# A change to a kernel

A Trainium2 kernel in Tile for eight cores. Each change is traced through the code before it is run; then its result is given, and at the end why.

## The inputs

From the reference program:

~~~python
kernel_name = 'mk_vit_tower_d1_tok_img1024_r4_26cbeb'
~~~

The reference program's inputs, by name, type and shape, before any split over the cores:

~~~text
x: bfloat16 [32, 3, 112, 112]
L0_tok_W: bfloat16 [256, 768]
L0_tok_b: bfloat16 [256]
L0_attn_w_attn: bfloat16 [256, 768]
L0_attn_w_proj: bfloat16 [256, 256]
L0_attn_lambda_q1: bfloat16 [8]
L0_attn_lambda_q2: bfloat16 [8]
L0_attn_lambda_k1: bfloat16 [8]
L0_attn_lambda_k2: bfloat16 [8]
L0_attn_gamma: bfloat16 [16]
L0_ffn_Wg: bfloat16 [16, 256]
L0_ffn_We_gate: bfloat16 [16, 128, 256]
L0_ffn_We_up: bfloat16 [16, 128, 256]
L0_ffn_We_down: bfloat16 [16, 256, 128]
L0_ffn_Ws_gate: bfloat16 [512, 256]
L0_ffn_Ws_up: bfloat16 [512, 256]
L0_ffn_Ws_down: bfloat16 [256, 512]
L0_ffn_Wsg: bfloat16 [1, 256]
~~~

## The kernel

This version passes the check below.

~~~python
from contextlib import ExitStack
import ml_dtypes
import numpy as np
import concourse.bass as bass
import concourse.tile as tile
from concourse import mybir
from concourse.kernels.custom_comms.mesh import tile_mesh_allgather_device
F32 = mybir.dt.float32
I32 = mybir.dt.int32
BF = mybir.dt.bfloat16
ACT = mybir.ActivationFunctionType
ALU = mybir.AluOpType
AX = mybir.AxisListType
PS = bass.MemoryType.PSUM
NEG = -1.0e30
LN_EPS = 1e-5
def input_shard_spec():
    return {"x": (("core_a", "core_b", "hbm"), None, None, None)}
def _tables():
    idn = np.eye(128, dtype=np.float32)
    hm = np.zeros((128, 4), np.float32)
    for p in range(128):
        hm[p, (p % 32) // 8] = 0.125
    i2 = np.zeros((128, 128), np.float32)
    mask_s = np.zeros((128, 49), np.float32)
    negi = np.zeros((128, 98), np.float32)
    mcols = np.zeros((128, 56), np.float32)
    esel = np.zeros((128, 4, 64), np.float32)
    for h in (0, 64):
        for t in range(49):
            i2[h + t, t] = 1.0
            i2[h + t, 64 + t] = 1.0
            mask_s[h + t, t + 1:] = NEG
            mcols[h + t, t + 1:49] = -NEG
            esel[h + 8 + t, :, t] = 1.0
        for cj in range(8):
            esel[h + cj, cj // 2, 0:49] = 1.0
    for i in range(2):
        for t in range(49):
            negi[64 * i + t, 49 * i + t] = -1.0
    ta = np.concatenate([idn, hm], axis=1)
    tb = np.concatenate([i2, mask_s, negi, mcols, esel.reshape(128, -1)], axis=1)
    return ta.astype(ml_dtypes.bfloat16), tb.astype(ml_dtypes.bfloat16)
RSEED = float(0x5F3759DF - (1 << 22))
def kernel(tc, ins, outs):
    nc = tc.nc
    out = outs[0]
    tab_a, tab_b = _tables()
    ta_d = nc.inline_tensor(tab_a, "tab_a")
    tb_d = nc.inline_tensor(tab_b, "tab_b")
    nosync = mybir.DependencyInfo(mybir.DependencyClass.NoSync, mybir.DependencyReason.DATA)
    with (
        tc.tile_pool(name="const", bufs=1) as cp,
        tc.tile_pool(name="wk", bufs=1) as wk,
        tc.tile_pool(name="rot", bufs=2) as rot,
        tc.tile_pool(name="hps", bufs=1, space=PS) as hps,
        tc.tile_pool(name="sps", bufs=2, space=PS) as sps,
        ExitStack() as scope,
    ):
        bps = scope.enter_context(tc.tile_pool(name="bps", bufs=2, space=PS))
        mps = []
        def big(name, dt=F32):
            n = 512 if dt == F32 else 1024
            return bps.tile([128, 2, n], dt, name=name, tag="big")
        def sm(name):
            return sps.tile([128, 512], F32, name=name, tag="sm")
        xin = cp.tile([84, 1792], BF, name="xin")
        xsrc = ins["x"].rearrange("b c (g y) w -> (b c g) (y w)", g=7)
        nc.sync.dma_start(out=xin[:, 0:896], in_=xsrc[:, 0:896])
        nc.sync.dma_start(out=xin[:, 896:1792], in_=xsrc[:, 896:1792])
        ta = cp.tile([128, 132], BF, name="ta")
        nc.scalar.dma_start(out=ta[:], in_=ta_d[:, :])
        idb = ta[:, 0:128]
        wt = cp.tile([128, 6, 256], BF, name="wt")
        nc.sync.dma_start_transpose(out=wt[:], in_=ins["L0_tok_W"][:, :])
        brow = cp.tile([1, 256], BF, name="brow")
        nc.scalar.dma_start(out=brow[:], in_=ins["L0_tok_b"][:].rearrange("(o d) -> o d", o=1))
        wqkv = cp.tile([128, 2, 768], BF, name="wqkv")
        nc.scalar.dma_start(out=wqkv[:], in_=ins["L0_attn_w_attn"].rearrange("(k p) n -> p k n", p=128))
        lv = cp.tile([128, 4, 8], BF, name="lv")
        for i, k in enumerate(("lambda_q1", "lambda_q2", "lambda_k1", "lambda_k2")):
            nc.gpsimd.dma_start(out=lv[:, i, :], in_=ins["L0_attn_" + k][:].rearrange("(o d) -> o d", o=1).to_broadcast([128, 8]))
        tb = cp.tile([128, tab_b.shape[1]], BF, name="tb")
        nc.gpsimd.dma_start(out=tb[:], in_=tb_d[:, :])
        i2 = tb[:, 0:128]
        mask_s = tb[:, 128:177]
        negi = tb[:, 177:275]
        mcols = tb[:, 275:331]
        esel = tb[:, 331:587].rearrange("p (c m) -> p c m", c=4)
        wproj = cp.tile([128, 2, 256], BF, name="wproj")
        wpv = ins["L0_attn_w_proj"].rearrange("(c r q) n -> c q r n", c=2, r=2)
        for c in range(2):
            nc.gpsimd.dma_start(out=wproj[64 * c:64 * c + 64], in_=wpv[c])
        gam = cp.tile([128, 1], BF, name="gam")
        with nc.allow_non_contiguous_dma(reason="16-value gamma and 256-value gate row"):
            nc.gpsimd.dma_start(out=gam[:, :], in_=ins["L0_attn_gamma"][:].rearrange("(o d u) -> o d u", o=1, u=1).to_broadcast([8, 16, 1]))
            wgt = cp.tile([128, 2, 32], BF, name="wgt")
            nc.gpsimd.dma_start(out=wgt[:, :, 16:17], in_=ins["L0_ffn_Wsg"].rearrange("o (k p) -> p k o", p=128))
        NE = 20
        wg = cp.tile([128, 2, NE * 128], BF, name="wg")
        wu = cp.tile([128, 2, NE * 128], BF, name="wu")
        wd = cp.tile([128, NE, 256], BF, name="wd")
        nc.sync.dma_start_transpose(out=wgt[:, :, 0:16], in_=ins["L0_ffn_Wg"][:, :])
        nc.sync.dma_start_transpose(out=wg[:, :, 2048:2560], in_=ins["L0_ffn_Ws_gate"][:, :])
        nc.sync.dma_start_transpose(out=wu[:, :, 2048:2560], in_=ins["L0_ffn_Ws_up"][:, :])
        nc.sync.dma_start_transpose(out=wd[:, 16:20, :], in_=ins["L0_ffn_Ws_down"][:, :])
        for q in range(4):
            e0 = 4 * q
            nc.sync.dma_start_transpose(out=wg[:, :, 512 * q:512 * q + 512], in_=ins["L0_ffn_We_gate"][e0:e0 + 4].rearrange("e h d -> (e h) d"))
            nc.sync.dma_start_transpose(out=wu[:, :, 512 * q:512 * q + 512], in_=ins["L0_ffn_We_up"][e0:e0 + 4].rearrange("e h d -> (e h) d"))
            nc.sync.dma_start_transpose(out=wd[:, e0:e0 + 4, :].rearrange("p e d -> p (e d)"), in_=ins["L0_ffn_We_down"][e0:e0 + 4].rearrange("e d h -> (e d) h"))
        nc.scalar.preload_act_table_set("natural_log_exp_and_others")
        warm = cp.tile([128, 512], BF, name="warm")
        nc.vector.memset(warm[:], 0.0)
        ones = cp.tile([1, 128], BF, name="ones")
        nc.vector.memset(ones[:], 1.0)
        epsb = cp.tile([128, 1], F32, name="epsb")
        nc.vector.memset(epsb[:, 0:1], LN_EPS)
        xh = wk.tile([128, 2, 4, 64], BF, name="xh")
        xl = wk.tile([128, 2, 4, 64], BF, name="xl")
        nc.gpsimd.memset(xh[:], 0.0)
        nc.gpsimd.memset(xl[:], 0.0)
        vaug = wk.tile([128, 2, 16, 32], F32, name="vaug")
        nc.gpsimd.memset(vaug[:], 0.0)
        nc.gpsimd.memset(vaug[:, :, :, 16:17], 1.0)
        msb = [wk.tile([128, 2, 130], BF, name=f"msb{u}") for u in range(4)]
        for m in msb:
            nc.gpsimd.memset(m[:], 0.0)
            nc.gpsimd.tensor_copy(m[:].rearrange("p r (h x) -> p r h x", x=65)[:, :, 0, 8:64], mcols.unsqueeze(1).to_broadcast([128, 2, 56]))
            nc.gpsimd.tensor_copy(m[:, :, 72:128], mcols.unsqueeze(1).to_broadcast([128, 2, 56]))
        sqs = [wk.tile([98, 8, 17], F32, name=f"sq{u}") for u in range(4)]
        for q_ in sqs:
            nc.gpsimd.memset(q_[:, :, 16:17], 8.0e-5)
        nwarm = [0]
        def warm_hb(n, p=1):
            for _ in range(n):
                nc.tensor.matmul(hb[p][:, 256:512], warm[:, 0:128], warm[:, 0:256], start=False, stop=True, skip_group_check=True)
        def keep_warm(n, dst=None):
            if dst is None:
                nwarm[0] += 1
                dst = big(f"wps{nwarm[0]}")[:, 0, :]
            for _ in range(n):
                nc.tensor.matmul(dst, warm[:, 0:128], warm[:, 0:dst.shape[-1]], start=True, stop=True, skip_group_check=True)
        with tc.manual_schedule(engines={mybir.EngineType.PE}):
            keep_warm(6)
            xps = [sps.tile([128, 1024], BF, name=f"xps{h}", tag="sm") for h in range(2)]
            xr = wk.tile([84, 7, 16, 16], BF, name="xr")
            xiv = xin[:].rearrange("p (y g w) -> p g y w", y=16, g=7)
            for h in range(2):
                xl_ = nc.vector.tensor_copy(xr[:, :, 8 * h:8 * h + 8, :], xiv[:, :, 8 * h:8 * h + 8, :])
            for h in range(2):
                for gx in range(7):
                    src = xr[:, gx, 8 * h:8 * h + 8, :].rearrange("p y w -> p (y w)")
                    nc.tensor.transpose(xps[h][:, 84 * gx:84 * gx + 84], src, idb[0:84, 0:84])
            keep_warm(2)
            pat = wk.tile([128, 2, 3, 4, 49], BF, name="pat")
            for p in range(2):
                for h in range(2):
                    for b in (2 * p, 2 * p + 1):
                        src = xps[h][:, 0:588].rearrange("p (x b c g) -> p b c g x", x=7, b=4, c=3)[:, b]
                        dst = pat[:, h, :, b].rearrange("p c (g x) -> p c g x", g=7)
                        if h == 0:
                            pc_ = nc.vector.tensor_copy(dst, src)
                        else:
                            nc.scalar.copy(dst, src)
            idf = cp.tile([128, 128], F32, name="idf")
            ic = nc.vector.tensor_copy(idf[:], idb)
            hmask = cp.tile([128, 4], F32, name="hmask")
            hc = nc.vector.tensor_copy(hmask[:], ta[:, 128:132])
            for x_ in (ic, hc):
                tc.add_manual_dep(x_.ins, pc_.ins.name, nosync, reason="after patches")
            hb = [hps.tile([128, 512], F32, name=f"hb{p}") for p in range(2)]
            for p in range(2):
                for h in range(2):
                    for c in range(3):
                        nc.tensor.matmul(hb[p][0:98, 0:256], pat[:, h, c, 2 * p:2 * p + 2, :].rearrange("q b t -> q (b t)"), wt[:, 2 * c + h, :],
                                         start=(h == 0 and c == 0), stop=False, skip_group_check=True)
                nc.tensor.matmul(hb[p][0:98, 0:256], ones[:, 0:98], brow[:], start=False, stop=True, skip_group_check=True)
            keep_warm(3)
        def rsqrt_col(v, scale, bias, nm):
            n = v.shape[0]
            hv = rot.tile([n, 1], F32, name=f"hv{nm}")
            nc.vector.tensor_scalar(hv[:], v, 0.5 * scale, 0.5 * bias, op0=ALU.mult, op1=ALU.add)
            y = rot.tile([n, 3], F32, name=f"ry{nm}")
            b = rot.tile([n, 2], F32, name=f"rb{nm}")
            nc.vector.tensor_scalar(y[:, 0:1].bitcast(I32), hv[:].bitcast(I32), -0.5, RSEED, op0=ALU.mult, op1=ALU.add)
            for i in range(2):
                yi = y[:, i:i + 1]
                nc.vector.tensor_scalar(b[:, i:i + 1], yi, yi, hv[:], op0=ALU.mult, op1=ALU.mult)
                nc.vector.scalar_tensor_tensor(y[:, i + 1:i + 2], b[:, i:i + 1], 1.5, yi, op0=ALU.subtract, op1=ALU.mult)
            return y[:, 2:3]
        exps = []
        lns = {}
        def ln_stats(nm, p, on_act):
            st = rot.tile([98, 6], F32, name=f"st{nm}{p}")
            nc.vector.bn_stats(st[:], hb[p][0:98, 0:256])
            mv = rot.tile([98, 2], F32, name=f"mv{nm}{p}")
            nc.vector.bn_aggr(mv[:], st[:])
            if on_act:
                lv_ = rot.tile([98, 2], F32, name=f"lv{nm}{p}")
                nc.scalar.activation(lv_[:, 0:1], mv[:, 1:2], ACT.Ln, bias=epsb[0:98, 0:1])
                exps.append(nc.scalar.activation(lv_[:, 1:2], lv_[:, 0:1], ACT.Exp, scale=-0.5))
                rs = lv_[:, 1:2]
            else:
                rs = rsqrt_col(mv[:, 1:2], 1.0, LN_EPS, f"{nm}{p}")
            lns[nm, p] = (mv, rs)
        def ln_apply(nm, p, act_halves):
            mv, rs = lns[nm, p]
            xn = wk.tile([98, 256], F32, name=f"xn{nm}{p}")
            if act_halves:
                nb = rot.tile([98, 1], F32, name=f"nb{nm}{p}")
                nc.vector.scalar_tensor_tensor(nb[:], mv[:, 0:1], -1.0, rs, op0=ALU.mult, op1=ALU.mult)
            for k in range(2):
                dst, src = xn[:, 128 * k:128 * k + 128], hb[p][0:98, 128 * k:128 * k + 128]
                if k in act_halves:
                    nc.scalar.activation(dst, src, ACT.Identity, bias=nb[:], scale=rs)
                else:
                    nc.vector.tensor_scalar(dst, src, mv[:, 0:1], rs, op0=ALU.subtract, op1=ALU.mult)
            return xn
        kt = [wk.tile([128, 2, 2, 64], F32, name=f"kt{p}") for p in range(2)]
        for k_ in kt:
            nc.gpsimd.memset(k_[:, :, :, 49:64], 0.0)
        qsb = [wk.tile([128, 2, 98], F32, name=f"qsb{p}") for p in range(2)]
        qbd = [wk.tile([128, 2, 4, 98], F32, name=f"qbd{p}") for p in range(2)]
        kbd = [wk.tile([128, 2, 4, 98], F32, name=f"kbd{p}") for p in range(2)]
        qks, vpss = [None] * 2, [None] * 2
        def ln_t(p, wu_):
            xn = ln_apply("a", p, (0, 1) if p else (1,))
            xt = sm(f"xt{p}")
            keep_warm(wu_, xt[:])
            for k in range(2):
                nc.tensor.transpose(xt[:, 98 * k:98 * k + 98], xn[:, 128 * k:128 * k + 128], idf[0:98, 0:98])
            sv = xt[:, 0:196].rearrange("q (k i t) -> q k i t", k=2, i=2)
            hv = xh[:, :, 2 * p:2 * p + 2, 0:49]
            nc.scalar.copy(hv, sv)
            nc.vector.tensor_tensor(xl[:, :, 2 * p:2 * p + 2, 0:49], sv, hv, op=ALU.subtract)
        def qk_mm(p, lo, wu_=0):
            if not lo:
                qks[p] = sm(f"qk{p}")
                keep_warm(wu_, qks[p][:])
            qkv = qks[p][:, 0:392].rearrange("q (z c t) -> q z c t", z=2, c=2)
            src = xl if lo else xh
            for z in (0, 1):
                for c in range(2):
                    for k in range(2):
                        nc.tensor.matmul(qkv[:, z, c], wqkv[:, k, 256 * z + 128 * c:256 * z + 128 * c + 128],
                                         src[:, k, 2 * p:2 * p + 2, 0:49], start=(not lo and k == 0 and z == 0 and c == 0), stop=lo, skip_group_check=True)
        def qk_out(p):
            qkv = qks[p][:, 0:392].rearrange("q (z c t) -> q z c t", z=2, c=2)
            nc.scalar.copy(kt[p][:, :, :, 0:49], qkv[:, 1].rearrange("q c (i t) -> q c i t", i=2))
            nc.scalar.copy(qsb[p][:], qkv[:, 0])
            for j in range(4):
                kd = kbd[p][:, :, j, :].rearrange("q c (i t) -> q c i t", i=2)
                if j == 2 and p == 0:
                    nc.scalar.mul(kd, kt[p][:, :, :, 0:49], hmask[:, j:j + 1])
                else:
                    nc.vector.tensor_scalar(kd, kt[p][:, :, :, 0:49], hmask[:, j:j + 1], None, op0=ALU.mult)
            for j in range(4):
                if j < 2 and p == 0:
                    nc.scalar.mul(qbd[p][:, :, j, :], qsb[p][:], hmask[:, j:j + 1])
                else:
                    nc.vector.tensor_scalar(qbd[p][:, :, j, :], qsb[p][:], hmask[:, j:j + 1], None, op0=ALU.mult)
        def v_mm(p, lo, wu_=0):
            if not lo:
                vpss[p] = sm(f"vps{p}")
                keep_warm(wu_, vpss[p][:])
            src = xl if lo else xh
            for k in range(2):
                nc.tensor.matmul(vpss[p][:, 0:256], src[:, k, 2 * p:2 * p + 2, :].rearrange("q i t -> q (i t)"),
                                 wqkv[:, k, 512:768], start=(not lo and k == 0), stop=lo, skip_group_check=True)
            if lo:
                nc.scalar.copy(vaug[:, p, :, 0:16], vpss[p][:, 0:256].rearrange("q (n d) -> q n d", d=16))
        nlam = cp.tile([128, 1], F32, name="nlam")
        gam4 = cp.tile([128, 1], F32, name="gam4")
        def consts(after):
            lp = cp.tile([128, 2, 8], F32, name="lp")
            a = nc.vector.tensor_tensor(lp[:], lv[:, 0:2, :], lv[:, 2:4, :], op=ALU.mult)
            g = nc.vector.tensor_scalar(gam4[:], gam[:], 3.2, None, op0=ALU.mult)
            for x in (a, g):
                tc.add_manual_dep(x.ins, after.ins.name, nosync, reason="late constants")
            ls = cp.tile([128, 2], F32, name="ls")
            nc.vector.tensor_reduce(ls[:], lp[:], axis=AX.X, op=ALU.add)
            le = cp.tile([128, 2], F32, name="le")
            exps.append(nc.scalar.activation(le[:], ls[:], ACT.Exp))
            nc.vector.tensor_scalar(nlam[:], le[:, 1:2], le[:, 0:1], 0.2, op0=ALU.subtract, op1=ALU.subtract)
        sts, pts, opss, o2s, maxs = {}, {}, {}, {}, {}
        sbs = {}
        def s_mask(u):
            sb = sbs[u] = big(f"sb{u}")
            for rl in range(2):
                nc.tensor.matmul(sb[:, rl, 0:392], i2[64 * rl:64 * rl + 49, :],
                                 mask_s[64 * rl:64 * rl + 49, :].unsqueeze(1).to_broadcast([49, 8, 49]),
                                 start=True, stop=False, skip_group_check=True)
        def s_mm(units):
            for c in range(2):
                for i in range(2):
                    for u in units:
                        p, rr = divmod(u, 2)
                        for rl in range(2):
                            r = 2 * rr + rl
                            nc.tensor.matmul(sbs[u][64 * i:64 * i + 49, rl, 196 * c:196 * c + 196],
                                             qsb[p][32 * r:32 * r + 32, c, 49 * i:49 * i + 49], kbd[p][32 * r:32 * r + 32, c, :, 49 * i:49 * i + 49],
                                             start=False, stop=True, skip_group_check=True)
            for u in units:
                maxs[u] = nc.vector.tensor_reduce(msb[u][:].rearrange("p r (h x) -> p r h x", x=65)[:, :, :, 0:8:2],
                                                  sbs[u][:, :, 0:392].rearrange("p r (q h s) -> p r h q s", h=2, s=49),
                                                  axis=AX.X, op=ALU.max)
        def t_mm(u):
            st = sts[u] = big(f"st{u}")
            p, rr = divmod(u, 2)
            for c in range(2):
                for i in range(2):
                    for rl in range(2):
                        r = 2 * rr + rl
                        nc.tensor.matmul(st[64 * i:64 * i + 64, rl, 196 * c:196 * c + 196],
                                         kt[p][32 * r:32 * r + 32, c, i, :], qbd[p][32 * r:32 * r + 32, c, :, 49 * i:49 * i + 49],
                                         start=(c == 0), stop=False, skip_group_check=True)
        mtss = {}
        def neg_max(u):
            mp = sm(f"mp{u}") if u < 2 else hb[u - 2][:, 256:512]
            for rl in range(2):
                for h in range(2):
                    nc.tensor.matmul(mp[64 * rl:64 * rl + 64, 98 * h:98 * h + 98], msb[u][:, rl, 64 * h:64 * h + 64], negi,
                                     start=(u < 2 and h == 0), stop=(h == 1), skip_group_check=True)
            mts = mtss[u] = rot.tile([128, 2, 2, 49], BF, name=f"mts{u}", tag="mts")
            nc.scalar.copy(mts[:].rearrange("p h i t -> p (h i t)"), mp[:, 0:196])
        def softmax_t(u):
            st, mts = sts[u], mtss[u]
            for q in range(4):
                for i in range(2):
                    for rl in range(2):
                        nc.tensor.matmul(st[64 * i:64 * i + 64, rl, 98 * q:98 * q + 98],
                                         esel[64 * rl:64 * rl + 64, q, :], mts[64 * rl:64 * rl + 64, :, i, :],
                                         start=False, stop=True, skip_group_check=True)
            pt = wk.tile([128, 2, 8, 49], F32, name=f"pt{u}")
            exps.append(nc.scalar.activation(pt[:].rearrange("p r h t -> p r (h t)"), st[:, :, 0:392], ACT.Exp))
            pts[u] = pt
        ots = {}
        def pv(u, warmups=0):
            p, rr = divmod(u, 2)
            pt = pts[u]
            if u >= 2:
                ob = big(f"ops{u}")
                ops = [ob[:, i, :] for i in range(2)]
            else:
                ops = [sm(f"ops{u}{i}")[:] for i in range(2)]
            keep_warm(warmups, ops[0])
            for rl in range(2):
                r = 2 * rr + rl
                for c in range(2):
                    for jj in range(2):
                        for i in range(2):
                            qd = 2 * c + jj
                            nc.tensor.matmul(ops[i][32 * qd:32 * qd + 32, 98 * rl:98 * rl + 98],
                                             vaug[64 * i:64 * i + 49, p, 8 * c + 2 * r + jj, :],
                                             pt[64 * i:64 * i + 49, rl, 4 * c + 2 * jj:4 * c + 2 * jj + 2, :],
                                             start=True, stop=True)
            opss[u] = ops
        def ot_copy(u):
            ops = opss[u]
            ot = ots[u] = wk.tile([128, 4, 2, 49], F32, name=f"ot{u}")
            for i in range(2):
                otc = nc.scalar.copy(ot[:, :, i, :], ops[i][:, 0:196].rearrange("q (m t) -> q m t", m=4))
            if u == 3:
                exps.append(otc)
        pst = {}
        rhs = [wk.tile([98, 2, 8], F32, name=f"rh{p}") for p in range(2)]
        def post_a(u):
            ot = ots[u]
            tps = sm(f"tps{u}")
            tq = tps[0:98, :].rearrange("t (a c r q) -> t a r c q", a=2, c=2, r=2)
            for rl in range(2):
                for a in range(2):
                    nc.tensor.transpose(tq[:, a, rl], ot[:, 2 * rl + a].rearrange("q i t -> q (i t)"), idf[:])
            tv = tps[0:98, :].rearrange("t (a n d) -> t a n d", a=2, n=8, d=32)
            rc = rot.tile([98, 2, 8], F32, name=f"rc{u}")
            nc.vector.reciprocal(rc[:], tv[:, :, :, 16])
            aa = rot.tile([98, 2, 8, 16], F32, name=f"aa{u}")
            nc.vector.tensor_tensor(aa[:], tv[:, :, :, 0:16], rc[:].unsqueeze(3).to_broadcast([98, 2, 8, 16]), op=ALU.mult)
            oo = rot.tile([98, 8, 16], F32, name=f"oo{u}")
            nc.vector.scalar_tensor_tensor(oo[:], aa[:, 1], nlam[0:98], aa[:, 0], op0=ALU.mult, op1=ALU.add)
            sq = sqs[u]
            if u == 0:
                nc.scalar.activation(sq[:, :, 0:16], oo[:], ACT.Square, scale=float(np.sqrt(0.5)))
            else:
                nc.vector.scalar_tensor_tensor(sq[:, :, 0:16], oo[:], 0.5, oo[:], op0=ALU.mult, op1=ALU.mult)
            hv = rhs[u // 2][:, u % 2]
            nc.vector.tensor_reduce(hv, sq[:], axis=AX.X, op=ALU.add)
            pst[u] = (oo, hv)
        def post_b_act(p):
            y = wk.tile([98, 2, 2, 8], F32, name=f"ya{p}")
            nc.scalar.activation(y[:, 0], rhs[p][:], ACT.Ln, scale=2.0)
            exps.append(nc.scalar.activation(y[:, 1], y[:, 0], ACT.Exp, scale=-0.5))
            for rr in (1, 0):
                o2_of(2 * p + rr, y[:, 1, rr])
        def o2_of(u, y):
            o2 = o2s[u] = rot.tile([98, 8, 16], F32, name=f"o2{u}")
            nc.vector.tensor_tensor(o2[:], pst[u][0][:], y.unsqueeze(2).to_broadcast([98, 8, 16]), op=ALU.mult)
        def post_b_pair(p):
            hv = rhs[p][:]
            y = wk.tile([98, 3, 2, 8], F32, name=f"yp{p}")
            g = wk.tile([98, 2, 2, 8], F32, name=f"yg{p}")
            b = wk.tile([98, 2, 2, 8], F32, name=f"yb{p}")
            nc.vector.tensor_scalar(y[:, 0].bitcast(I32), hv.bitcast(I32), -0.5, RSEED, op0=ALU.mult, op1=ALU.add)
            nc.vector.tensor_tensor(g[:, 0], hv, y[:, 0], op=ALU.mult)
            nc.vector.tensor_tensor(b[:, 0], g[:, 0], y[:, 0], op=ALU.mult)
            nc.vector.scalar_tensor_tensor(y[:, 1], b[:, 0], 1.5, y[:, 0], op0=ALU.subtract, op1=ALU.mult)
            nc.vector.scalar_tensor_tensor(g[:, 1], b[:, 0], 1.5, g[:, 0], op0=ALU.subtract, op1=ALU.mult)
            nc.vector.tensor_tensor(b[:, 1], g[:, 1], y[:, 1], op=ALU.mult)
            nc.vector.scalar_tensor_tensor(y[:, 2], b[:, 1], 1.5, y[:, 1], op0=ALU.subtract, op1=ALU.mult)
            for rr in range(2):
                o2_of(2 * p + rr, y[:, 2, rr])
        xos = {}
        def proj_t(u):
            op_ = sm(f"op{u}")
            nc.tensor.transpose(op_[:, 0:98], o2s[u][:].rearrange("t n d -> t (n d)"), idf[0:98, 0:98])
            xoh = rot.tile([128, 98], BF, name=f"xoh{u}")
            xol = rot.tile([128, 98], BF, name=f"xol{u}")
            nc.scalar.mul(xoh[:], op_[:, 0:98], gam4[:])
            nc.vector.scalar_tensor_tensor(xol[:], op_[:, 0:98], gam4[:], xoh[:], op0=ALU.mult, op1=ALU.subtract)
            xos[u] = (xoh, xol)
        def proj(u, part):
            p, rr = divmod(u, 2)
            nc.tensor.matmul(hb[p][0:98, 0:256], xos[u][part][:], wproj[:, rr, :], start=False, stop=True, skip_group_check=True)
        xb = [wk.tile([128, 2, 98], BF, name=f"xb{p}") for p in range(2)]
        xbl = [wk.tile([128, 2, 98], BF, name=f"xbl{p}") for p in range(2)]
        wr = [wk.tile([98, 17], BF, name=f"wr{p}") for p in range(2)]
        silus = []
        x2s, lgs = {}, {}
        xms = {}
        def ln2_n(p, on_act):
            ln_stats("b", p, on_act)
            xms[p] = ln_apply("b", p, ())
        def ln2_t(p):
            xm = xms[p]
            x2 = sm(f"x2{p}")
            for k in range(2):
                nc.tensor.transpose(x2[:, 98 * k:98 * k + 98], xm[:, 128 * k:128 * k + 128], idf[0:98, 0:98])
            sv = x2[:, 0:196].rearrange("q (k t) -> q k t", k=2)
            nc.scalar.copy(xb[p][:], sv)
            nc.vector.tensor_tensor(xbl[p][:], sv, xb[p][:], op=ALU.subtract)
        def router(p):
            lg = hb[p][:, 472:512]
            n = 0
            for src in (xb[p], xbl[p]):
                for k in range(2):
                    nc.tensor.matmul(lg[0:98, 0:17], src[:, k, :], wgt[:, k, 0:17], start=False, stop=True, skip_group_check=True)
                    n += 1
            ll = rot.tile([98, 16], F32, name=f"ll{p}")
            nc.vector.tensor_copy(ll[:], lg[0:98, 0:16])
            t8 = rot.tile([98, 8], F32, name=f"t8{p}")
            nc.vector.max(t8[:], ll[:])
            th = rot.tile([98, 2], F32, name=f"th{p}")
            nc.vector.tensor_tensor(th[:, 0:1], t8[:, 0:1], t8[:, 1:2], op=ALU.subtract)
            nc.vector.tensor_copy(th[:, 1:2], lg[0:98, 16:17])
            tt = rot.tile([98, 2], F32, name=f"tt{p}")
            silus.append(nc.scalar.activation(tt[:], th[:], ACT.Tanh, scale=0.5))
            w2 = rot.tile([98, 1], F32, name=f"w2{p}")
            nc.vector.tensor_scalar(w2[:], tt[:, 0:1], -0.5, 0.5, op0=ALU.mult, op1=ALU.add)
            nc.vector.tensor_scalar(wr[p][:, 16:17], tt[:, 1:2], 0.5, 0.5, op0=ALU.mult, op1=ALU.add)
            nc.vector.memset(t8[:, 2:8], 3.0e38)
            ml = rot.tile([98, 16], F32, name=f"ml{p}")
            nc.vector.match_replace(out=ml[:], in_to_replace=t8[:], in_values=ll[:], imm_value=-3.0e38)
            sel = rot.tile([98, 16], F32, name=f"sel{p}")
            nc.vector.tensor_tensor(sel[:], ml[:], ll[:], op=ALU.not_equal)
            eq = rot.tile([98, 16], F32, name=f"eq{p}")
            nc.vector.tensor_scalar(eq[:], ll[:], t8[:, 0:1], tt[:, 0:1], op0=ALU.is_equal, op1=ALU.mult)
            nc.vector.scalar_tensor_tensor(wr[p][:, 0:16], eq[:], w2[:], sel[:], op0=ALU.add, op1=ALU.mult)
        every = wk.tile([98, 2, 8, 256], BF, name="every")
        hus = {}
        def moe_up(p, g):
            gu = [mps[0].tile([128, 512], F32, name=f"gu{p}{g}{z}", tag="gu") for z in range(2)]
            for z, w in ((0, wg), (1, wu)):
                for e in range(4):
                    m = 4 * g + e
                    for k in range(2):
                        nc.tensor.matmul(gu[z][:, 98 * e:98 * e + 98], w[:, k, 128 * m:128 * m + 128], xb[p][:, k, :],
                                         start=(k == 0), stop=(k == 1), skip_group_check=True)
            sg = rot.tile([128, 392], BF, name=f"sg{p}{g}", tag="sg")
            silus.append(nc.scalar.activation(sg[:], gu[0][:, 0:392], ACT.Silu))
            if (p, g) in wss:
                hu = rot.tile([128, 4, 98], BF, name=f"hu{p}{g}", tag="hu")
                nc.vector.tensor_tensor(hu[:], gu[1][:, 0:392].rearrange("p (e t) -> p e t", e=4), wss[p, g], op=ALU.mult)
                hh = hhs[p, g] = rot.tile([128, 4, 98], BF, name=f"hh{p}{g}", tag="hh", bufs=3)
                nc.vector.tensor_tensor(hh[:], sg[:].rearrange("p (e t) -> p e t", e=4), hu[:], op=ALU.mult)
            elif p == 0:
                us = rot.tile([128, 392], BF, name=f"us{p}{g}", tag="us")
                nc.scalar.copy(us[:], gu[1][:, 0:392])
                hu = hus[p, g] = wk.tile([128, 392], BF, name=f"hu{p}{g}")
                nc.gpsimd.tensor_tensor(hu[:], sg[:], us[:], op=ALU.mult)
            else:
                hu = hus[p, g] = wk.tile([128, 392], BF, name=f"hu{p}{g}")
                nc.vector.tensor_tensor(hu[:], sg[:], gu[1][:, 0:392], op=ALU.mult)
        hhs, wss = {}, {}
        def moe_w(p, g):
            wbp = sm(f"wb{p}{g}")
            ne = 1 if g == 4 else 4
            for e in range(ne):
                m = 4 * g + e
                nc.tensor.matmul(wbp[:, 98 * e:98 * e + 98], wr[p][:, m:m + 1].to_broadcast([98, 128]),
                                 idb[0:98, 0:98], start=True, stop=True, skip_group_check=True)
            wsrc = wbp[:, 0:98 * ne].rearrange("p (e t) -> p e t", e=ne)
            if p == 0 or g != 4:
                ws = rot.tile([128, ne, 98], BF, name=f"ws{p}{g}", tag=f"ws{ne}")
                nc.scalar.copy(ws[:], wsrc)
                wsrc = ws[:]
            if g == 4:
                wsrc = wsrc.to_broadcast([128, 4, 98])
            if (p, g) not in hus:
                wss[p, g] = wsrc
                return
            hh = hhs[p, g] = rot.tile([128, 4, 98], BF, name=f"hh{p}{g}", tag="hh", bufs=3)
            huv = hus[p, g][:].rearrange("p (e t) -> p e t", e=4)
            nc.vector.tensor_tensor(hh[:], huv, wsrc, op=ALU.mult)
        def moe_down(p, g):
            for e in range(4):
                nc.tensor.matmul(hb[p][0:98, 0:256], hhs[p, g][:, e, :], wd[:, 4 * g + e, :],
                                 start=False, stop=True, skip_group_check=True)
        def gather(p):
            mine = wk.tile([98, 256], BF, name=f"mine{p}")
            nc.scalar.copy(mine[:], hb[p][0:98, 0:256])
            ev = every[:, p]
            tile_mesh_allgather_device(tc, ev, mine[:], "R p f -> S p R f", replica_groups=[list(range(8))])
            ov = out.rearrange("(r p i) t d -> p (i t) r d", r=8, p=2)[p]
            nc.sync.dma_start(out=ov, in_=ev)
        HP = lambda: tc.high_priority(offset=2000)
        with tc.manual_schedule(engines={mybir.EngineType.PE}):
            ln_stats("a", 0, True)
            ln_stats("a", 1, True)
            ln_t(0, 0)
            qk_mm(0, False, 2)
            qk_mm(0, True)
            qk_out(0)
            ln_t(1, 2)
            v_mm(0, False, 1)
            s_mask(0)
            s_mask(1)
            s_mm([0, 1])
            qk_mm(1, False)
            qk_mm(1, True)
            v_mm(0, True)
            neg_max(0)
            qk_out(1)
            t_mm(0)
            softmax_t(0)
            v_mm(1, False)
            v_mm(1, True)
            consts(maxs[1])
            neg_max(1)
            t_mm(1)
            softmax_t(1)
        with tc.manual_schedule(engines={mybir.EngineType.PE, mybir.EngineType.Activation}):
            pv(0)
            s_mask(2)
            s_mm([2])
            ot_copy(0)
            pv(1)
            s_mask(3)
            s_mm([3])
            ot_copy(1)
            neg_max(2)
            warm_hb(1)
            post_a(0)
            post_a(1)
            t_mm(2)
            softmax_t(2)
            warm_hb(2)
            neg_max(3)
            t_mm(3)
            post_b_act(0)
            softmax_t(3)
            warm_hb(1)
            pv(2)
            proj_t(1)
            proj_t(0)
            warm_hb(2)
            proj(1, 0)
            proj(0, 0)
            proj(1, 1)
            proj(0, 1)
            ot_copy(2)
            ln2_n(0, True)
            post_a(2)
            pv(3)
            ot_copy(3)
            post_a(3)
            warm_hb(7)
        scope.pop_all().close()
        with ExitStack() as scope2, tc.manual_schedule(engines={mybir.EngineType.PE}):
            mps.append(scope2.enter_context(tc.tile_pool(name="mps", bufs=4, space=PS)))
            with HP():
                ln2_t(0)
            warm_hb(3)
            moe_up(0, 4)
            with HP():
                post_b_pair(1)
            router(0)
            moe_up(0, 0)
            moe_up(0, 1)
            moe_up(0, 2)
            with HP():
                proj_t(2)
                proj_t(3)
                proj(2, 0)
                proj(3, 0)
                proj(2, 1)
                proj(3, 1)
                ln2_n(1, False)
            moe_w(0, 4)
            moe_w(0, 0)
            moe_w(0, 3)
            moe_up(0, 3)
            moe_w(0, 1)
            moe_down(0, 4)
            moe_down(0, 0)
            moe_w(0, 2)
            moe_down(0, 1)
            moe_down(0, 3)
            with HP():
                ln2_t(1)
            moe_down(0, 2)
            gather(0)
            moe_up(1, 4)
            with HP():
                router(1)
            moe_up(1, 0)
            moe_up(1, 1)
            moe_w(1, 4)
            moe_w(1, 0)
            moe_w(1, 2)
            moe_up(1, 2)
            moe_down(1, 4)
            moe_w(1, 1)
            moe_down(1, 0)
            moe_w(1, 3)
            moe_up(1, 3)
            moe_down(1, 1)
            moe_down(1, 2)
            moe_down(1, 3)
            gather(1)
        pre = nc.scalar.preload_act_table_set("silu_and_others")
        for x in exps:
            tc.add_manual_dep(pre.ins, x.ins.name, nosync, reason="table order")
        for x in silus:
            tc.add_manual_dep(x.ins, pre.ins.name, nosync, reason="table order")
~~~

## The check

Each version is built for the chip and then run in the instruction-level simulator with its race detector on. The run must end, and the outputs must be finite and agree with the reference within bounds. A version can fail by a data race, a semaphore race, a deadlock, NaN or inf, wrong values, a read of memory that it has not written, or a refusal by the build. The simulator fills memory that was never written with NaN and refuses most reads of bytes that still belong to an earlier tile. Tile gives a tile its slot at its first write; tiles of one tag take their slots in the order in which the code first writes them, while other ready work may be reordered; a deadlock over slots is found when the kernel is built.

## Change 1, to the kernel above

~~~diff
--- before.py
+++ after.py
@@ -116,6 +116,8 @@
         nc.vector.memset(ones[:], 1.0)
         epsb = cp.tile([128, 1], F32, name="epsb")
         nc.vector.memset(epsb[:, 0:1], LN_EPS)
+        mhalf = cp.tile([128, 1], F32, name="mhalf")
+        nc.vector.memset(mhalf[:], -0.5)
         xh = wk.tile([128, 2, 4, 64], BF, name="xh")
         xl = wk.tile([128, 2, 4, 64], BF, name="xl")
         nc.gpsimd.memset(xh[:], 0.0)
@@ -177,18 +179,12 @@
                                          start=(h == 0 and c == 0), stop=False, skip_group_check=True)
                 nc.tensor.matmul(hb[p][0:98, 0:256], ones[:, 0:98], brow[:], start=False, stop=True, skip_group_check=True)
             keep_warm(3)
-        def rsqrt_col(v, scale, bias, nm):
+        def rsqrt_col(v, nm):
             n = v.shape[0]
-            hv = rot.tile([n, 1], F32, name=f"hv{nm}")
-            nc.vector.tensor_scalar(hv[:], v, 0.5 * scale, 0.5 * bias, op0=ALU.mult, op1=ALU.add)
-            y = rot.tile([n, 3], F32, name=f"ry{nm}")
-            b = rot.tile([n, 2], F32, name=f"rb{nm}")
-            nc.vector.tensor_scalar(y[:, 0:1].bitcast(I32), hv[:].bitcast(I32), -0.5, RSEED, op0=ALU.mult, op1=ALU.add)
-            for i in range(2):
-                yi = y[:, i:i + 1]
-                nc.vector.tensor_scalar(b[:, i:i + 1], yi, yi, hv[:], op0=ALU.mult, op1=ALU.mult)
-                nc.vector.scalar_tensor_tensor(y[:, i + 1:i + 2], b[:, i:i + 1], 1.5, yi, op0=ALU.subtract, op1=ALU.mult)
-            return y[:, 2:3]
+            y = rot.tile([n, 2], F32, name=f"ry{nm}")
+            nc.gpsimd.tensor_scalar(y[:, 0:1], v, LN_EPS, None, op0=ALU.add)
+            nc.gpsimd.tensor_tensor(y[:, 1:2], y[:, 0:1], mhalf[0:n], op=ALU.pow)
+            return y[:, 1:2]
         exps = []
         lns = {}
         def ln_stats(nm, p, on_act):
@@ -202,7 +198,7 @@
                 exps.append(nc.scalar.activation(lv_[:, 1:2], lv_[:, 0:1], ACT.Exp, scale=-0.5))
                 rs = lv_[:, 1:2]
             else:
-                rs = rsqrt_col(mv[:, 1:2], 1.0, LN_EPS, f"{nm}{p}")
+                rs = rsqrt_col(mv[:, 1:2], f"{nm}{p}")
             lns[nm, p] = (mv, rs)
         def ln_apply(nm, p, act_halves):
             mv, rs = lns[nm, p]
@@ -324,6 +320,8 @@
                                      start=(u < 2 and h == 0), stop=(h == 1), skip_group_check=True)
             mts = mtss[u] = rot.tile([128, 2, 2, 49], BF, name=f"mts{u}", tag="mts")
             nc.scalar.copy(mts[:].rearrange("p h i t -> p (h i t)"), mp[:, 0:196])
+            if u >= 2:
+                nc.vector.memset(mp[:, 0:196], 0.0)
         def softmax_t(u):
             st, mts = sts[u], mtss[u]
             for q in range(4):
@@ -402,12 +400,18 @@
             g = wk.tile([98, 2, 2, 8], F32, name=f"yg{p}")
             b = wk.tile([98, 2, 2, 8], F32, name=f"yb{p}")
             nc.vector.tensor_scalar(y[:, 0].bitcast(I32), hv.bitcast(I32), -0.5, RSEED, op0=ALU.mult, op1=ALU.add)
+            yield
             nc.vector.tensor_tensor(g[:, 0], hv, y[:, 0], op=ALU.mult)
+            yield
             nc.vector.tensor_tensor(b[:, 0], g[:, 0], y[:, 0], op=ALU.mult)
+            yield
             nc.vector.scalar_tensor_tensor(y[:, 1], b[:, 0], 1.5, y[:, 0], op0=ALU.subtract, op1=ALU.mult)
             nc.vector.scalar_tensor_tensor(g[:, 1], b[:, 0], 1.5, g[:, 0], op0=ALU.subtract, op1=ALU.mult)
+            yield
             nc.vector.tensor_tensor(b[:, 1], g[:, 1], y[:, 1], op=ALU.mult)
+            yield
             nc.vector.scalar_tensor_tensor(y[:, 2], b[:, 1], 1.5, y[:, 1], op0=ALU.subtract, op1=ALU.mult)
+            yield
             for rr in range(2):
                 o2_of(2 * p + rr, y[:, 2, rr])
         xos = {}
@@ -424,7 +428,9 @@
             nc.tensor.matmul(hb[p][0:98, 0:256], xos[u][part][:], wproj[:, rr, :], start=False, stop=True, skip_group_check=True)
         xb = [wk.tile([128, 2, 98], BF, name=f"xb{p}") for p in range(2)]
         xbl = [wk.tile([128, 2, 98], BF, name=f"xbl{p}") for p in range(2)]
-        wr = [wk.tile([98, 17], BF, name=f"wr{p}") for p in range(2)]
+        wr = [wk.tile([98, 4, 32], BF, name=f"wr{p}") for p in range(2)]
+        for w_ in wr:
+            nc.gpsimd.memset(w_[:], 0.0)
         silus = []
         x2s, lgs = {}, {}
         xms = {}
@@ -439,82 +445,112 @@
             sv = x2[:, 0:196].rearrange("q (k t) -> q k t", k=2)
             nc.scalar.copy(xb[p][:], sv)
             nc.vector.tensor_tensor(xbl[p][:], sv, xb[p][:], op=ALU.subtract)
-        def router(p):
+        th_ = [wk.tile([98, 2], F32, name=f"th{p}") for p in range(2)]
+        def router_mm(p):
             lg = hb[p][:, 472:512]
-            n = 0
             for src in (xb[p], xbl[p]):
                 for k in range(2):
                     nc.tensor.matmul(lg[0:98, 0:17], src[:, k, :], wgt[:, k, 0:17], start=False, stop=True, skip_group_check=True)
-                    n += 1
-            ll = rot.tile([98, 16], F32, name=f"ll{p}")
-            nc.vector.tensor_copy(ll[:], lg[0:98, 0:16])
+        def router_w(p):
+            lg = hb[p][:, 472:512]
+            ll = rot.tile([98, 17], F32, name=f"ll{p}")
+            nc.vector.tensor_copy(ll[:], lg[0:98, 0:17])
+            yield
             t8 = rot.tile([98, 8], F32, name=f"t8{p}")
-            nc.vector.max(t8[:], ll[:])
-            th = rot.tile([98, 2], F32, name=f"th{p}")
-            nc.vector.tensor_tensor(th[:, 0:1], t8[:, 0:1], t8[:, 1:2], op=ALU.subtract)
-            nc.vector.tensor_copy(th[:, 1:2], lg[0:98, 16:17])
+            nc.vector.max(t8[:], ll[:, 0:16])
+            yield
+            nc.vector.tensor_tensor(th_[p][:, 0:1], t8[:, 0:1], t8[:, 1:2], op=ALU.subtract)
+            nc.vector.tensor_copy(th_[p][:, 1:2], ll[:, 16:17])
             tt = rot.tile([98, 2], F32, name=f"tt{p}")
-            silus.append(nc.scalar.activation(tt[:], th[:], ACT.Tanh, scale=0.5))
+            silus.append(nc.scalar.activation(tt[:], th_[p][:], ACT.Tanh, scale=0.5))
+            yield
+            nc.vector.memset(t8[:, 2:8], 3.0e38)
+            ml = rot.tile([98, 16], F32, name=f"ml{p}")
+            nc.vector.match_replace(out=ml[:], in_to_replace=t8[:], in_values=ll[:, 0:16], imm_value=-3.0e38)
+            yield
+            sel = rot.tile([98, 16], F32, name=f"sel{p}")
+            nc.vector.tensor_tensor(sel[:], ml[:], ll[:, 0:16], op=ALU.not_equal)
+            yield
             w2 = rot.tile([98, 1], F32, name=f"w2{p}")
             nc.vector.tensor_scalar(w2[:], tt[:, 0:1], -0.5, 0.5, op0=ALU.mult, op1=ALU.add)
-            nc.vector.tensor_scalar(wr[p][:, 16:17], tt[:, 1:2], 0.5, 0.5, op0=ALU.mult, op1=ALU.add)
-            nc.vector.memset(t8[:, 2:8], 3.0e38)
-            ml = rot.tile([98, 16], F32, name=f"ml{p}")
-            nc.vector.match_replace(out=ml[:], in_to_replace=t8[:], in_values=ll[:], imm_value=-3.0e38)
-            sel = rot.tile([98, 16], F32, name=f"sel{p}")
-            nc.vector.tensor_tensor(sel[:], ml[:], ll[:], op=ALU.not_equal)
+            yield
+            nc.vector.tensor_scalar(wr[p][:, :, 16:17], tt[:, 1:2].unsqueeze(1).to_broadcast([98, 4, 1]), 0.5, 0.5, op0=ALU.mult, op1=ALU.add)
+            yield
             eq = rot.tile([98, 16], F32, name=f"eq{p}")
-            nc.vector.tensor_scalar(eq[:], ll[:], t8[:, 0:1], tt[:, 0:1], op0=ALU.is_equal, op1=ALU.mult)
-            nc.vector.scalar_tensor_tensor(wr[p][:, 0:16], eq[:], w2[:], sel[:], op0=ALU.add, op1=ALU.mult)
+            nc.vector.tensor_scalar(eq[:], ll[:, 0:16], t8[:, 0:1], tt[:, 0:1], op0=ALU.is_equal, op1=ALU.mult)
+            yield
+            nc.vector.scalar_tensor_tensor(wr[p][:, :, 0:16], eq[:].unsqueeze(1).to_broadcast([98, 4, 16]), w2[:],
+                                           sel[:].unsqueeze(1).to_broadcast([98, 4, 16]), op0=ALU.add, op1=ALU.mult)
+        def run(*gens):
+            gens = list(gens)
+            while gens:
+                for g_ in list(gens):
+                    try:
+                        next(g_)
+                    except StopIteration:
+                        gens.remove(g_)
         every = wk.tile([98, 2, 8, 256], BF, name="every")
-        hus = {}
-        def moe_up(p, g):
-            gu = [mps[0].tile([128, 512], F32, name=f"gu{p}{g}{z}", tag="gu") for z in range(2)]
-            for z, w in ((0, wg), (1, wu)):
+        gus, sgs, uss, hus, hhs, wss, wts = {}, {}, {}, {}, {}, {}, {}
+        def up(p, g, zs=(0, 1)):
+            for z in zs:
+                gu = gus[p, g, z] = mps[0].tile([128, 512], F32, name=f"gu{p}{g}{z}", tag="gu")
+                w = (wg, wu)[z]
                 for e in range(4):
                     m = 4 * g + e
                     for k in range(2):
-                        nc.tensor.matmul(gu[z][:, 98 * e:98 * e + 98], w[:, k, 128 * m:128 * m + 128], xb[p][:, k, :],
+                        nc.tensor.matmul(gu[:, 98 * e:98 * e + 98], w[:, k, 128 * m:128 * m + 128], xb[p][:, k, :],
                                          start=(k == 0), stop=(k == 1), skip_group_check=True)
-            sg = rot.tile([128, 392], BF, name=f"sg{p}{g}", tag="sg")
-            silus.append(nc.scalar.activation(sg[:], gu[0][:, 0:392], ACT.Silu))
-            if (p, g) in wss:
-                hu = rot.tile([128, 4, 98], BF, name=f"hu{p}{g}", tag="hu")
-                nc.vector.tensor_tensor(hu[:], gu[1][:, 0:392].rearrange("p (e t) -> p e t", e=4), wss[p, g], op=ALU.mult)
-                hh = hhs[p, g] = rot.tile([128, 4, 98], BF, name=f"hh{p}{g}", tag="hh", bufs=3)
-                nc.vector.tensor_tensor(hh[:], sg[:].rearrange("p (e t) -> p e t", e=4), hu[:], op=ALU.mult)
-            elif p == 0:
-                us = rot.tile([128, 392], BF, name=f"us{p}{g}", tag="us")
-                nc.scalar.copy(us[:], gu[1][:, 0:392])
-                hu = hus[p, g] = wk.tile([128, 392], BF, name=f"hu{p}{g}")
-                nc.gpsimd.tensor_tensor(hu[:], sg[:], us[:], op=ALU.mult)
-            else:
-                hu = hus[p, g] = wk.tile([128, 392], BF, name=f"hu{p}{g}")
-                nc.vector.tensor_tensor(hu[:], sg[:], gu[1][:, 0:392], op=ALU.mult)
-        hhs, wss = {}, {}
-        def moe_w(p, g):
+        def v4(t):
+            return t.rearrange("p (e t) -> p e t", e=4)
+        def tl(nm, p, g):
+            return wk.tile([128, 4, 98], BF, name=f"{nm}{p}{g}")
+        def sg(p, g):
+            t = sgs[p, g] = tl("sg", p, g)
+            silus.append(nc.scalar.activation(t[:], v4(gus[p, g, 0][:, 0:392]), ACT.Silu))
+        def us(p, g):
+            t = uss[p, g] = tl("us", p, g)
+            nc.scalar.copy(t[:], v4(gus[p, g, 1][:, 0:392]))
+        def hu(p, g, eng=None):
+            t = hus[p, g] = tl("hu", p, g)
+            src = uss[p, g][:] if (p, g) in uss else v4(gus[p, g, 1][:, 0:392])
+            (eng or nc.vector).tensor_tensor(t[:], sgs[p, g][:], src, op=ALU.mult)
+        def hw(p, g):
+            t = hus[p, g] = tl("hu", p, g)
+            nc.vector.tensor_tensor(t[:], v4(gus[p, g, 1][:, 0:392]), wss[p, g], op=ALU.mult)
+        def hh(p, g, eng=None, w=True):
+            t = hhs[p, g] = tl("hh", p, g)
+            (eng or nc.vector).tensor_tensor(t[:], hus[p, g][:], wss[p, g] if w else sgs[p, g][:], op=ALU.mult)
+        def wt_(p):
+            ps = sm(f"wT{p}")
+            nc.tensor.matmul(ps[:, 0:98], wr[p][:].rearrange("t r e -> t (r e)"), idb[0:98, 0:98], start=True, stop=True, skip_group_check=True)
+            wts[p] = wk.tile([128, 98], BF, name=f"wT{p}s")
+            nc.scalar.copy(wts[p][:], ps[:, 0:98])
+        def wb(p, g):
             wbp = sm(f"wb{p}{g}")
             ne = 1 if g == 4 else 4
             for e in range(ne):
-                m = 4 * g + e
-                nc.tensor.matmul(wbp[:, 98 * e:98 * e + 98], wr[p][:, m:m + 1].to_broadcast([98, 128]),
-                                 idb[0:98, 0:98], start=True, stop=True, skip_group_check=True)
-            wsrc = wbp[:, 0:98 * ne].rearrange("p (e t) -> p e t", e=ne)
-            if p == 0 or g != 4:
-                ws = rot.tile([128, ne, 98], BF, name=f"ws{p}{g}", tag=f"ws{ne}")
-                nc.scalar.copy(ws[:], wsrc)
-                wsrc = ws[:]
-            if g == 4:
-                wsrc = wsrc.to_broadcast([128, 4, 98])
-            if (p, g) not in hus:
-                wss[p, g] = wsrc
-                return
-            hh = hhs[p, g] = rot.tile([128, 4, 98], BF, name=f"hh{p}{g}", tag="hh", bufs=3)
-            huv = hus[p, g][:].rearrange("p (e t) -> p e t", e=4)
-            nc.vector.tensor_tensor(hh[:], huv, wsrc, op=ALU.mult)
-        def moe_down(p, g):
+                c = 32 * e + 4 * g + e
+                nc.tensor.matmul(wbp[:, 98 * e:98 * e + 98], idb[32 * e:32 * e + 32, c:c + 1].to_broadcast([32, 128]),
+                                 wts[p][32 * e:32 * e + 32, :], start=True, stop=True, skip_group_check=True)
+            ws = wk.tile([128, ne, 98], BF, name=f"ws{p}{g}")
+            nc.scalar.copy(ws[:], wbp[:, 0:98 * ne].rearrange("p (e t) -> p e t", e=ne))
+            wss[p, g] = ws[:] if ne == 4 else ws[:].to_broadcast([128, 4, 98])
+        def down(p, g):
+            for e in range(4):
+                for c in range(2):
+                    nc.tensor.matmul(hb[p][:, 256 + 98 * c:354 + 98 * c], wd[:, 4 * g + e, 128 * c:128 * c + 128], hhs[p, g][:, e, :],
+                                     start=False, stop=True, skip_group_check=True)
+        def down_row(p, g):
             for e in range(4):
                 nc.tensor.matmul(hb[p][0:98, 0:256], hhs[p, g][:, e, :], wd[:, 4 * g + e, :],
+                                 start=False, stop=True, skip_group_check=True)
+        ysb = {}
+        def back_copy(p):
+            ysb[p] = wk.tile([128, 196], BF, name=f"ysb{p}")
+            nc.scalar.copy(ysb[p][:], hb[p][:, 256:452])
+        def back_mm(p):
+            for c in range(2):
+                nc.tensor.matmul(hb[p][0:98, 128 * c:128 * c + 128], ysb[p][:, 98 * c:98 * c + 98], idb,
                                  start=False, stop=True, skip_group_check=True)
         def gather(p):
             mine = wk.tile([98, 256], BF, name=f"mine{p}")
@@ -585,60 +621,102 @@
             ot_copy(3)
             post_a(3)
             warm_hb(7)
+        pre = nc.scalar.preload_act_table_set("silu_and_others")
         scope.pop_all().close()
-        with ExitStack() as scope2, tc.manual_schedule(engines={mybir.EngineType.PE}):
+        allm = {mybir.EngineType.PE, mybir.EngineType.Activation, mybir.EngineType.DVE, mybir.EngineType.Pool}
+        with ExitStack() as scope2, tc.manual_schedule(engines=allm):
             mps.append(scope2.enter_context(tc.tile_pool(name="mps", bufs=4, space=PS)))
-            with HP():
-                ln2_t(0)
+            pool = nc.gpsimd
+            ln2_t(0)
             warm_hb(3)
-            moe_up(0, 4)
-            with HP():
-                post_b_pair(1)
-            router(0)
-            moe_up(0, 0)
-            moe_up(0, 1)
-            moe_up(0, 2)
-            with HP():
-                proj_t(2)
-                proj_t(3)
-                proj(2, 0)
-                proj(3, 0)
-                proj(2, 1)
-                proj(3, 1)
-                ln2_n(1, False)
-            moe_w(0, 4)
-            moe_w(0, 0)
-            moe_w(0, 3)
-            moe_up(0, 3)
-            moe_w(0, 1)
-            moe_down(0, 4)
-            moe_down(0, 0)
-            moe_w(0, 2)
-            moe_down(0, 1)
-            moe_down(0, 3)
-            with HP():
-                ln2_t(1)
-            moe_down(0, 2)
+            up(0, 4)
+            sg(0, 4)
+            us(0, 4)
+            hu(0, 4, pool)
+            router_mm(0)
+            up(0, 0)
+            up(0, 1, (0,))
+            sg(0, 0)
+            run(post_b_pair(1), router_w(0))
+            us(0, 0)
+            hu(0, 0, pool)
+            sg(0, 1)
+            proj_t(2)
+            proj_t(3)
+            up(0, 1, (1,))
+            us(0, 1)
+            hu(0, 1, pool)
+            up(0, 2, (0,))
+            proj(2, 0)
+            proj(3, 0)
+            sg(0, 2)
+            wt_(0)
+            up(0, 2, (1,))
+            proj(2, 1)
+            proj(3, 1)
+            wb(0, 4)
+            wb(0, 0)
+            ln_stats("b", 1, False)
+            hu(0, 2)
+            up(0, 3)
+            sg(0, 3)
+            wb(0, 1)
+            wb(0, 2)
+            wb(0, 3)
+            hh(0, 4)
+            hh(0, 0, pool)
+            xms[1] = ln_apply("b", 1, ())
+            down(0, 4)
+            hu(0, 3)
+            hh(0, 1)
+            down(0, 0)
+            ln2_t(1)
+            down(0, 1)
+            hh(0, 2)
+            down(0, 2)
+            hh(0, 3)
+            up(1, 4)
+            sg(1, 4)
+            us(1, 4)
+            hu(1, 4, pool)
+            router_mm(1)
+            up(1, 0)
+            down(0, 3)
+            sg(1, 0)
+            run(router_w(1))
+            us(1, 0)
+            hu(1, 0, pool)
+            back_copy(0)
+            up(1, 1)
+            wt_(1)
+            back_mm(0)
+            sg(1, 1)
+            hu(1, 1)
+            wb(1, 4)
+            wb(1, 0)
+            up(1, 2)
+            wb(1, 2)
+            sg(1, 2)
+            hh(1, 4)
+            hh(1, 0)
+            hw(1, 2)
+            wb(1, 3)
+            up(1, 3)
             gather(0)
-            moe_up(1, 4)
-            with HP():
-                router(1)
-            moe_up(1, 0)
-            moe_up(1, 1)
-            moe_w(1, 4)
-            moe_w(1, 0)
-            moe_w(1, 2)
-            moe_up(1, 2)
-            moe_down(1, 4)
-            moe_w(1, 1)
-            moe_down(1, 0)
-            moe_w(1, 3)
-            moe_up(1, 3)
-            moe_down(1, 1)
-            moe_down(1, 2)
-            moe_down(1, 3)
+            wb(1, 1)
+            sg(1, 3)
+            hh(1, 1)
+            hh(1, 2, w=False)
+            hw(1, 3)
+            hh(1, 3, w=False)
+            down(1, 4)
+            down(1, 0)
+            down(1, 1)
+            down(1, 2)
+            down_row(1, 3)
+            back_copy(1)
+            back_mm(1)
             gather(1)
-        pre = nc.scalar.preload_act_table_set("silu_and_others")
         for x in exps:
             tc.add_manual_dep(pre.ins, x.ins.name, nosync, reason="table order")
         for x in silus:
~~~

### Trace

1. Hunks in diff order.
- `mhalf`: new [128,1] F32 const, DVE memset -0.5.
- `rsqrt_col`: two Pool instructions on a [n,2] F32 `rot` tile; its caller drops two arguments.
- `neg_max`: for u >= 2, a DVE memset of `hb[u-2][:, 256:452]`.
- `post_b_pair`: becomes a generator.
- `wr`: [98,4,32] BF, zeroed by Pool.
- Router: split into `router_mm` and the generator `router_w`; `th_` moves to `wk`; `run` interleaves generators.
- MoE: `up, sg, us, hu, hw, hh, wt_, wb, down, down_row, back_copy, back_mm`. Tags `gu` (4 banks) and `sm` (2 banks) are kept; the SBUF tiles get a name each.
- Schedule: `pre` moves ahead of the second block, which now fixes the order of PE, Activation, DVE and Pool.

2. `rsqrt_col`. `v` is `mv[:, 1:2]`, in SBUF, so the Pool operands avoid PSUM. `y0 = var + 1e-5`, `y1 = y0 ** -0.5`, with `mhalf[0:98]` written by the early memset. The sign is positive; the old two steps of `(b - 1.5) * y` also ended positive. The Trainium skill does not say whether Pool takes `pow`; that part is not settled by a printed line.

3. The memset in `neg_max`. Are columns 256:452 safe to accumulate into? `hb[0]` gets one `start=True` write, M=98, at the beginning. By the Trainium skill's page on PSUM, that clears the bank's bits over ceil(98/32)*32 = 128 partitions. `neg_max(2)` then writes 128 partitions × 196 columns, overwriting and setting the bits. The ACT copy reads `mp`, then the memset writes zeros without changing bits. `down(0, g)` therefore adds to 0. For `hb[1]`, `warm_hb(1)` writes zeros before `neg_max(3)`, and the later warm matmuls add 0. Router columns 472:489 lie beyond 452. This closes on the memset covering exactly `256 + 98 * c`, c = 0, 1.

4. Generators. Both are called only inside `run(...)`. Trip 1 of `run(post_b_pair(1), router_w(0))` emits the seed of `y` and the copy to `ll`; trip 3 emits `b[:, 0]` and the tanh. At the end `o2_of` for u = 2, 3 precedes `proj_t(2)`. `tt` is issued on ACT before `w2` reads it. `match_replace` follows the memset of `t8[:, 2:8]`, and `th_` took `t8[:, 1:2]` from columns that memset leaves alone. This closes.

5. `wr` and `wt_`. Columns 17:32 hold zeros from Pool, columns 0:16 and 16 are written four times over. `wt_` puts weight m at row 32r + m. Matmul against `idb[0:98, 0:98]` gives [128,98] in one `sm` bank, copied to `wts[p]`. No unwritten bytes enter.

6. `wb`, indices. For e = 0, g = 0: c = 0; e = 3, g = 3: c = 96 + 12 + 3 = 111, row 15 of block 3, which is weight 15 = 4g + e. For g = 4: c = 16, the shared gate. The values would be right if each matmul landed.

7. `wb`, placement in the array. The contraction is 32 rows: `idb[32 * e:32 * e + 32, ...]` against `wts[p][32 * e:32 * e + 32, :]`. So e = 0, 1, 2, 3 use row tiles 0, 32, 64, 96 of one tiling mode. All four write `wbp[:, 98 * e:98 * e + 98]`: 392 fp32 columns, 1568 bytes, one bank, 128 partitions, so every quadrant. Does anything stand between them? They are issued back to back on PE; `wts[p]` is complete before the first, so the last three have no new operand to wait for. The columns are disjoint, but the Trainium skill's PSUM page gives the rule by bank × quadrant: two TensorE writes from different row tiles of one mode into one bank × quadrant collide, with an error at 4 or more columns. Here there are 98.

8. Does Tile's queue order suffice? The TensorE page of the Trainium skill has matmuls start and end in program order, yet those on different row groups run concurrently, starting about 4 ns apart. Order of starts and ends does not keep two streams out of one bank. Tile gives two TensorE instructions queue order only, which does not cover different row tiles.

9. Do the older matmuls share this pattern? In `s_mm` and `t_mm`, row block `r = 2 * rr + rl` goes to bank `rl`, one row tile per bank within the mode. `pv` sends row half `64 * i` to `ops[i]`, a bank each. `softmax_t` sends `64 * rl` to bank `rl`. The old `moe_w` contracted 98 rows, a single full-height row tile. So `wb` is the first place with several row tiles of one mode in one bank. First occurrence: `wb(0, 0)`; `wb(0, 4)` has one matmul only. This suspicion stays open against the kernel.

10. `gu` slots under the fixed order. Tile 5 (`gu010`) needs slot 1, read last by `sg(0, 4)`, earlier. Tile 8 (`gu021`) needs `us(0, 0)`, earlier. Tile 12 (`gu141`) needs `hu(0, 2)`, earlier. Tile 14 needs `hu(0, 3)`; tile 20 needs `hu(1, 1)`; both earlier. No wait points forward.

11. `sm` slots. `x2`, `op`, `wT` and `wb` tiles each have their last reader inside the function that makes them. No deadlock there. Four engines following one program order add no cycle.

12. Pool operands. `hu(..., pool)` is used for (0,4), (0,0), (0,1), (1,4), (1,0), each after its `us`; `hh(0, 0, pool)` reads `hus` and `ws`, all SBUF. No PSUM reaches Pool.

13. `down` and back. `down` gives [128 features, 98 tokens] per half c; `back_mm` multiplies `ysb.T` by identity into `hb[p][0:98, 128c:128c+128]`, adding to the residual. `down_row(1, 3)` adds its four experts directly. All five groups per p are counted once. BF `ysb` costs rounding of the same order as `mine`. These matmuls contract 128 rows, so no row tiles are involved.

14. `pre`. Every `exps` entry is made before it, every `silus` entry after it, so its manual edges form no cycle. The inside of `tile_mesh_allgather_device` is not printed; after `gather(0)` no Pool work of the kernel itself remains before `gather(1)`.

15. Space. The 43 named MoE tiles of 784 bytes come to about 33 KiB, partly replacing rotating ones; weights stand near 45 KiB, so the total is likely under 208 KiB.

16. Weighing. Values, slots and written bits close. The remaining fault is in `wb`: four row tiles of one mode writing one PSUM bank with no wait between them, met at `wb(0, 0)`. What keeps doubt is whether the race detector follows row tiles on one engine; Pool `pow` is a smaller doubt. The forecast is a PSUM bank conflict.

Verdict before the run: it fails with a data race (chance of passing: 42 in 100).

### Result

The version failed with a data race.

~~~text
concourse.bass_interp.WorkerRaceCondition: Worker process crashed during simulation: 1 (exit code 1), 2 (exit code 1), 3 (exit code 1), 4 (exit code 1), 5 (exit code 1), 6 (exit code 1), 7 (exit code 1), 8 (exit code 1)
Worker 1 raised bass_rust.PsumBankConflict: PSUM bank conflict (core 0): PE WRITE(wb00_937) and the earlier PE WRITE(wb00_937) both use PSUM bank 3, partitions 0-31, and nothing orders them: the earlier instruction is PE instruction #688 and engine PE is only synchronized with PE instructions through #664. PSUM collision: two Tensor Engine matmuls from different row tiles (stationary operands at SBUF partitions 0 and 32, tiling mode 32x128) write the same PSUM bank quadrant (partitions 0-127 and 0-127) without ordering. The PE array runs different row tiles of one tiling mode concurrently; on  [cut]
Prior Instruction I-938 :  PE Matmult out=[dt.float32@wb00_937_set:[[512, 128], [1, 98]]] in=[dt.bfloat16@wT0s_920_set:[[98, 32], [1, 98]], dt.bfloat16@ta_115_set:[[132, 32], [0, 128]]] start_tensor_calc=True stop_tensor_calc=True tile_size=(32, 128) tile_position=(0, 0) ldweights=False  layer=timed_kernel
Current Instruction I-939 :  PE Matmult out=[dt.float32@wb00_937_set+98:[[512, 128], [1, 98]]] in=[dt.bfloat16@wT0s_920_set+3136:[[98, 32], [1, 98]], dt.bfloat16@ta_115_set+4257:[[132, 32], [0, 128]]] start_tensor_calc=True stop_tensor_calc=True tile_size=(32, 128) tile_position=(32, 0) ldweights=False  layer=timed_kernel
Prior Instruction Traceback:
File "kernel.py", line 658, in kernel
wb(0, 0)
File "kernel.py", line 533, in wb
nc.tensor.matmul(wbp[:, 98 * e:98 * e + 98], idb[32 * e:32 * e + 32, c:c + 1].to_broadcast([32, 128]),
~~~

## Trying a fix

Step 7 found this fault: I-938 and I-939 are e = 0 and 1 of wb(0, 0), tile positions (0, 0) and (32, 0), both writing wb00_937, bank 3; PE #688 is unordered beyond #664. The message is cut after "concurrently; on". Full-height contraction leaves one row tile and needs no bank.

~~~diff
--- before.py
+++ after.py
@@ -531,6 +531,6 @@
             for e in range(ne):
                 c = 32 * e + 4 * g + e
-                nc.tensor.matmul(wbp[:, 98 * e:98 * e + 98], idb[32 * e:32 * e + 32, c:c + 1].to_broadcast([32, 128]),
-                                 wts[p][32 * e:32 * e + 32, :], start=True, stop=True, skip_group_check=True)
+                nc.tensor.matmul(wbp[:, 98 * e:98 * e + 98], idb[:, c:c + 1].to_broadcast([128, 128]),
+                                 wts[p][:], start=True, stop=True, skip_group_check=True)
             ws = wk.tile([128, ne, 98], BF, name=f"ws{p}{g}")
             nc.scalar.copy(ws[:], wbp[:, 0:98 * ne].rearrange("p (e t) -> p e t", e=ne))
~~~

Column c of the identity is zero outside row c, so contracting all 128 rows still returns weight 4g + e. Every row of wts[p] is written and finite, because Pool zeroes wr first. All matmuls of wb now use one full-height row tile, and no tile or bank is added. Still unproven in the run are Pool pow, back_copy and back_mm, and both gathers under the fixed Pool order. None shows a fault by reading, so a pass is likelier. Chance of passing: 80 in 100.

The patched version passed the check.

The pass confirms the forecast: full-height contraction in `wb` selects the same weights, and no second fault showed. The patch cures the fault for both values of `p`, because all matmuls of `wb` now share one row tile; the patched version was not run on a chip. It gives up the 32-row contraction, and the four copies in `wr` stay although one would now do. No other printed place needs mending.

## Why change 1 failed

The deciding rule stands in the message and in the Trainium skill's page on PSUM: different row tiles of one tiling mode may not write one bank × quadrant at the same time, and queue order between TensorE instructions does not prevent it. The same page records error 1004 on a chip at 4 or more fp32 columns per matmul; here there are 98. The replaced `moe_w` contracted all 98 rows, so it used a single row tile.

The trace in hindsight. The verdict was right. Step 7 decided it, with step 8 ruling out queue order and step 9 placing the first pair at `wb(0, 0)`. The doubt in step 16, "whether the race detector follows row tiles on one engine", is settled: it does. Step 2 left Pool `pow` open; the patched version keeps that line, so the build and the simulator accept it.

Step 15 counts its MoE tiles correctly. The calls make 10 `sg`, 5 `us`, 10 `hus` tiles (two through `hw`) and 10 `hh`, which is 35, plus 8 full `ws`: 43 tiles of 784 bytes, 33,712 bytes. Its "weights stand near 45 KiB" is too high: `wt`, `wqkv`, `wproj`, `wgt`, `wg`, `wu` and `wd` come to 38,016 bytes per partition, about 37 KiB. Its conclusion, that the total is under 208 KiB, stands.

To carry over. When a change splits a matmul's contraction into blocks at different start partitions, check that blocks in different row tiles of one tiling mode write different PSUM banks or different 32-partition quadrants of one bank, or are ordered by a wait or an explicit drain; disjoint columns and queue order do not suffice.
